# A change to a kernel

A Trainium2 kernel in raw Bass. Each change is traced through the code before it is run; then its result is given, and at the end why.

## The inputs

From the reference program:

~~~python
kernel_name = 'mk_flamingo_gated_d2_seqx_r2_a54e1a'
~~~

The reference program's inputs, by name, type and shape:

~~~text
x: float32 [8, 224, 512]
ctx_1024: float32 [8, 750, 512]
mask_BxSxS2_bf1: bool [8, 224, 750]
g_xattn: float32 [2]
g_ffn: float32 [2]
L0_xattn_Wq: float32 [512, 512]
L0_xattn_Wk: float32 [512, 512]
L0_xattn_Wv: float32 [512, 512]
L0_xattn_Wo: float32 [512, 512]
L0_ffn_w1: float32 [2048, 512]
L0_ffn_conv_w: float32 [2048, 1, 3]
L0_ffn_conv_b: float32 [2048]
L0_ffn_w2: float32 [512, 2048]
L1_xattn_Wq: float32 [512, 512]
L1_xattn_Wkv: float32 [512, 1024]
L1_xattn_Wo: float32 [512, 512]
L1_ffn_w_gate: float32 [1408, 512]
L1_ffn_w_up: float32 [1408, 512]
L1_ffn_w_down: float32 [512, 1408]
~~~

## The kernel

This version passes the check below. Parts that the changes do not touch are left out, as marked.

~~~python
from contextlib import ExitStack
import concourse.bass as bass
from concourse import mybir
F32 = mybir.dt.float32
BF16 = mybir.dt.bfloat16
I32 = mybir.dt.int32
U8 = mybir.dt.uint8
ALU = mybir.AluOpType
ACT = mybir.ActivationFunctionType
AX = mybir.AxisListType
P = 128
B, S, D, M = 8, 224, 512, 750
HALF = S // 2
KC = D // P
# ... lines 15 to 28 left out
        self.before = self.base + self.k
# ... lines 30 to 48 left out
class Item:
    def __init__(self, index, parity, last=None):
        self.index, self.parity, self.number = index, parity, last
    def __add__(self, n):
        if self.number is not None:
            return Item(self.index + n, (self.parity + n) % 2, self.number + n)
        return Item(self.index + n, (self.parity + n) % 2)
    def __eq__(self, other):
        return self.number is not None and self.number == other.number
    def exists(self):
        return self.number is None or 0 <= self.number < B
def cross_attention(nc, tag, x_in, x_out, ctx_t, ctx_parts, weights, gate, masks, H, fp4_weights=None):
    DK = D // H
    HC = H // KC
    G = HC // 2
    GROUPS = H // G
    VW = 2 * DK + 1
    scale = float(DK) ** -0.5
    stacked = DK == 32
    H2 = H // 2
    def quarter_units(q, b):
        kq = b + 1 if q < 3 else b + 2
        cc = (q + 1) % KC
        units = []
        if q == 3 and (b + 2).exists():
            units += [("X", 0, b + 2), ("X", 1, b + 2)]
        maxima = []
        if q == 2 and (b + 1).exists():
            maxima = [("M", 0, b + 1)]
        if q == 0 and b.exists() and b.number != 0 and stacked:
            maxima = [("M", 1, b)]
        chunk = [("K", (cc, 0), kq), ("K", (cc, 1), kq), ("Q", cc, kq)] if kq.exists() else []
# ... lines 81 to 89 stand in the diff
        return units
    def last_unit(q, b):
        return [("M", 1, b + 1)] if q == 3 and (b + 1).exists() and not stacked else []
    def slots_of(q, b):
        units = quarter_units(q, b)
        use = (2, 0) if len(units) <= 2 * HC else (2, 0, 1, 3)
        open_slots = sorted(4 * j + k for j in range(HC) for k in use)
        slots = [[] for _ in range(4 * HC)]
        at = [open_slots[i * len(open_slots) // len(units)] for i in range(len(units))]
        if q == 0 and not stacked and units and units[-1][0] == "V":
# ... lines 100 to 107 stand in the diff
    def prologue_steps(b):
        steps = [("X", 0, b), ("X", 1, b)]
        for cc in range(KC):
            steps += [("K", (cc, 0), b), ("K", (cc, 1), b), ("Q", cc, b)]
        for h in range(H):
            steps += [("heads", h, b)]
            steps += [("V", j, b) for j in range(NJ) if j * H // NJ == h]
            if h in (H2, H2 + 1):
                steps += [("X", h - H2, b + 1)]
            if h == H2 + 1:
                steps += [("M", 0, b)]
        return steps + [("M", 1, b), ("K", (0, 0), b + 1), ("K", (0, 1), b + 1), ("Q", 0, b + 1)]
    with ExitStack() as ctx:
        def sb(name, shape, dt):
            return ctx.enter_context(nc.sbuf_tensor(f"{tag}_{name}", shape, dt))
        def pb(name, shape):
            return ctx.enter_context(nc.psum_tensor(f"{tag}_{name}", shape, F32))
        sems = []
# ... lines 126 to 128 left out
        q_dram = nc.dram_tensor(f"{tag}_q", (KC, 2, P, S), BF16, kind="Internal").ap()
        k_dram = nc.dram_tensor(f"{tag}_k", (KC, 2, P, M), BF16, kind="Internal").ap()
        w_sb = sb("w", [P, 4, 2, KC, D], BF16)
        if stacked:
# ... lines 133 to 141 left out
        xin = sb("xin", [HALF, 2, D], F32)
        xn = sb("xn", [HALF, 2, D], F32)
        xnT = sb("xnT", [P, 2, KC, S], BF16)
        stats = sb("stats", [HALF, 2, 6], F32)
        mv = sb("mv", [HALF, 2, 2], F32)
        root = sb("root", [HALF, 7, 2], F32)
# ... lines 148 to 150 left out
        o32 = sb("o32", [P, 2 if stacked else 1, 2, D], F32)
# ... lines 152 to 181 left out
        def maxima_banks(b, h, s):
            return (sm, psum[:, 0:2, :], psum[:, 2:4, :])[(2 * h + s) % 3] if b.number == 0 else sm
# ... lines 184 to 192 left out
        if stacked:
# ... lines 194 to 197 left out
        xn_ready = sem("xn_ready")
# ... lines 199 to 249 left out
        if stacked:
# ... lines 251 to 257 left out
        def _(sp):
# ... lines 259 to 265 left out
            units = Units(pairs=pairs)
            def value(v):
                return v if isinstance(v, int) else sp.snap(v)
# ... lines 269 to 273 left out
                    parts_saved[kh], 16)
            def load_parts(b, kh):
                at = 0 if b.number == 0 else value(b.index)
                sp.dma_start(chl[:, :, :, kh * MK:(kh + 1) * MK].rearrange("p t c m -> p (t c) m"),
                             ctx_parts[bass.ds(at, 1), kh:kh + 1, :, :, :, :].rearrange(
                                 "o k p t c m -> p (o k t c) m")).then_inc(parts_in[kh], 16)
            def load_ctx(b, kh):
                if not stacked:
                    load_parts(b, kh)
                    return
                at = 0 if b.number == 0 else value(b.index)
                if not (b.number == 0 and kh == 0):
                    sp.wait_ge(ctx_split, value(b.index * 2 + kh))
                    settle()
                sp.dma_start(c32[:, :, :], ctx_t[bass.ds(at, 1), :, :, kh * MK:(kh + 1) * MK].rearrange(
                    "o p c m -> p (o c) m")).then_inc(ctx_in, 16)
                if not (b.number == 0 and kh == 0):
                    save_parts(at if kh == 1 else value(b.index - 1), 1 - kh)
            def load_x(b):
# ... lines 293 to 300 stand in the diff
            def load_masks(b):
                if not masks:
                    return
                if b.number == 0:
                    at = 0
                else:
                    at, turned = value(b.index), value(b.index * 2)
                    sp.wait_ge(mask_ready, turned)
                    settle()
                sp.dma_start(mask8[:, :, :], masks[0][bass.ds(at, 1), :, :].rearrange(
                    "o (s p) m -> p (o s) m", s=2)).then_inc(mask_in, 16)
                sp.dma_start(maskT8[:, :, :], masks[1][bass.ds(at, 1), :, :].rearrange(
                    "o (j p) s -> p (o j) s", j=NJ)).then_inc(maskT_in, 16)
            def load_residual(b):
                at, sent = value(b.index), value(b.index * 32 + 1)
                sp.wait_ge(out_sent, sent)
                settle()
                sp.dma_start(xo[:, :, :], x_in[bass.ds(at, 1), :, :, :].rearrange(
                    "o s p d -> p (o s) d")).then_inc(xres_in, 16)
            def store(b, s, n_done):
                at, n_done = value(b.index), value(n_done)
# ... lines 322 to 325 left out
            def regroup(b, cc, n_done, sent, tmp, dram, stack, width, parts):
                sp.wait_ge(unit_done, n_done)
                sp.dma_start(dram[cc].rearrange("a p n -> p a n"), tmp[:, cc % 2, :, :]).then_inc(sent, 16)
                n_used = value((b.index - 1) * H + (cc + 1) * HC)
                n_sent = value((b.index * KC + cc + 1) * 16)
                if b.number is None or b.number >= 2:
# ... lines 332 to 334 left out
                for (row, col), part in zip(((0, 0), (32, 0), (64, 0)) if stacked else ((0, 0), (64, 0), (0, 8)), parts):
                    c0 = col + cc * HC
                    sp.dma_start(stack[row:row + DK, b.parity, c0 * width:(c0 + HC) * width].rearrange(
                        "p (h n) -> p h n", h=HC), dram[cc, part].rearrange(
                        "(h p) n -> p h n", h=HC)).then_inc(st_in[cc], 16)
            def move_maxima(b, g, n_done):
                sp.wait_ge(unit_done, n_done)
                for part in range(3):
                    c0 = (0 if stacked else 8) + g * H2
# ... lines 344 to 346 left out
            def after_unit(unit):
                kind, k, b = unit
                n = units.next()
                if kind == "K" and k[1] == 1:
                    regroup(b, k[0], value(n), k_sent, k_tmp, k_dram, k_st, M, (0, 1, 0))
                elif kind == "Q":
                    regroup(b, k, value(n), q_sent, q_tmp, q_dram, q_st, S, (0, 0, 1))
                elif kind == "M":
                    move_maxima(b, k, n)
                elif kind == "OP":
# ... lines 357 to 360 left out
            def weight_pieces(q, b, unit):
                m = 4 * b.number + q - 2
                if unit[0] == "K" and unit[1][1] == 1 and 1 <= m <= FP4_PIECES:
                    sp.wait_ge(f_rounded, m + 1)
                    sp.dma_start(fp4_weights[m - 1][1], fw[:, (m - 1) % 2, :]).then_inc(fw_sent, 16)
                if unit[0] == "Q" and 1 <= m < FP4_PIECES - 1:
                    sp.wait_ge(fw_sent, m * 16)
                    load_weight_piece(m + 1)
            def prologue(b):
                load_x(b + 1)
                if fp4_weights:
                    for m in range(2):
                        load_weight_piece(m)
                if stacked:
                    load_ctx(b + 1, 0)
                for step in prologue_steps(b):
                    if step[0] == "heads":
                        if step[1] == 0:
                            load_masks(b + 1)
                        continue
                    if stacked and step == ("M", 1, b):
                        load_ctx(b + 1, 1)
                    n = after_unit(step)
                    if not stacked and step[0] == "V" and step[1] in (NJ // 2 - 1, NJ - 1):
                        sp.wait_ge(unit_done, n)
                        load_ctx(b + 1, step[1] * 2 // NJ)
            def quarter(q, b):
# ... lines 388 to 395 stand in the diff
                    save_parts(B - 1, 1)
                if q == 0 and (b + -1).exists():
                    load_residual(b + -1)
                for unit in quarter_units(q, b) + last_unit(q, b):
# ... lines 400 to 406 stand in the diff
                            load_ctx(b + 2, 0)
                        if unit[:2] == ("V", NJ - 1):
                            sp.wait_ge(unit_done, value(n))
                            settle()
                            load_ctx(b + 2, 1)
            sp.sem_inc(out_sent, 1)
            row = Item(0, 0, 0)
            load_x(row)
            load_ctx(row, 0)
            load_weights()
            load_ctx(row, 1)
            load_masks(row)
            sp.wait_ge(w_hi, 4)
            sp.wait_ge(w_lo, 4)
            def enter(i):
                units.enter_loop(i)
            def leave():
                units.leave_loop()
            walk(sp.Fori, quarter, prologue, enter, leave, pairs)
            sp.wait_ge(out_sent, B * 2 * 16 + 1)
            if stacked:
                for kh in range(2):
                    sp.wait_ge(parts_saved[kh], B * 16)
            if fp4_weights:
                sp.wait_ge(fw_sent, FP4_PIECES * 16)
        @block.gpsimd
        def _(pool):
            chain = Chain(pool, pool_own)
            chain.link(nc.gpsimd.memset(ident[:, :], 0.0))
            nc.gpsimd.affine_select(out=ident[:, :], in_=ident[:, :], compare_op=ALU.not_equal, fill=1.0, base=0,
                                    pattern=[[-1, P]], channel_multiplier=1).then_inc(preset, 1)
            nc.gpsimd.memset(root[:, 4, :], EPS)
            nc.gpsimd.memset(root[:, 5, :], -0.5)
            chain.link(nc.gpsimd.memset(root[:, 6, :], 1.5))
            nc.gpsimd.memset(v_st[:, :, :, :, DK:DK + 1], 1.0).then_inc(preset, 1)
            def row_roots(b):
# ... lines 443 to 449 stand in the diff
                for n in range(2):
                    chain.link(nc.gpsimd.tensor_tensor(t, y, y, ALU.mult))
                    chain.link(nc.gpsimd.tensor_tensor(t, t, half_v, ALU.mult))
                    chain.link(nc.gpsimd.tensor_tensor(t, t, three_halves, ALU.add))
                    ins = nc.gpsimd.tensor_tensor(y, y, t, ALU.mult)
                    if n == 0:
                        chain.link(ins)
                ins.then_inc(roots, 1)
            row_roots(Item(0, 0, 0))
            pool.wait_ge(preset, 2)
            pool.wait_ge(w_hi, 4)
            pool.wait_ge(w_lo, 4)
            ones = k_st[m_row:m_row + 3, :, 0:16 * M] if stacked else k_st[m_row:m_row + 3, :, 8 * M:16 * M]
            nc.gpsimd.memset(ones, 1.0).then_inc(preset, 1)
            if masks:
                pool.wait_ge(preset, 3)
                nc.gpsimd.tensor_copy(ident_b[:, :], ident[:, :]).then_inc(preset, 1)
            def prologue(b):
                pool.wait_ge(preset, 4 if masks else 3)
                row_roots(b + 1)
# ... lines 470 to 476 stand in the diff
                        if not (b.number == 0 and h < 2):
                            pool.wait_ge(pv_done, hd - 1)
                        for n in range(3):
                            cols = slice(n * 2 * S, (n + 1) * 2 * S)
                            ins = nc.gpsimd.tensor_tensor(p_hl[0:MC, h % 2, 1, cols], p32[0:MC, h % 2, cols],
                                                          p_hl[0:MC, h % 2, 0, cols], ALU.subtract)
                        ins.then_inc(plo_done, 1)
                if fp4_weights and b.number is None:
                    round_weights(q, b)
            def round_weights(q, b):
                par = q % 2
                pool.wait_ge(f_scaled, b.index * 4 + q - 1)
                halves = [slice(n * FP4_COLS // 2, (n + 1) * FP4_COLS // 2) for n in range(2)]
                for op in (ALU.add, ALU.subtract):
                    for cols in halves:
                        ins = nc.gpsimd.tensor_tensor(ft[:, cols], ft[:, cols], fw[:, par, cols], op)
                    chain.link(ins)
                for cols in halves:
# ... lines 495 to 500 left out
        def _(act):
            units = Units()
# ... lines 503 to 510 left out
            def split_ctx(b, kh, after):
                if not stacked:
                    return
                if after is not None:
                    act.wait_ge(unit_mm, after)
                act.wait_ge(ctx_in, (b.index * 2 + kh + 1) * 16)
                if b.number != 0:
                    act.wait_ge(parts_saved[kh], b.index * 16)
                nc.scalar.activation(chl[:, 0, :, kh * MK:(kh + 1) * MK], c32[:, :, :], ACT.Copy).then_inc(ctx_hi, 1)
            def mask_bias(b):
                if masks:
                    act.wait_ge(mask_in, (b.index + 1) * 16)
                    if b.number is None or b.number >= 2:
# ... lines 524 to 526 left out
            def mask_bias_t(b):
                if masks:
                    act.wait_ge(maskT_in, (b.index + 1) * 16)
                    if b.number is None or b.number >= 2:
# ... lines 531 to 533 left out
            def unit_hi_part(unit):
                kind, k, b = unit
                if unit[:2] == ("K", (0, 0)) and (b.number == 1 or not stacked and b.number != 0):
                    split_ctx(b, 1, None)
                n = units.next()
                bank = units.bank()
                if kind == "OP":
                    return
                act.wait_ge(unit_mm, n)
                if kind == "K":
                    cc, kh = k
                    if b.number is None or b.number > 0 or cc >= 2:
# ... lines 546 to 548 left out
                elif kind == "Q":
                    ins = nc.scalar.activation(q_tmp[:, k % 2, 0, :], bank[:, 0:S], ACT.Copy)
                elif kind == "V":
                    if k == 0 and (b.number is None or b.number >= 2):
# ... lines 553 to 555 left out
                elif kind == "X":
                    ins = nc.scalar.activation(xnT[:, 0, :, k * HALF:(k + 1) * HALF],
                                               bank[:, 0:KC * HALF].rearrange("p (c s) -> p c s", c=KC), ACT.Copy)
                elif kind == "M":
                    if b.number is None or b.number > 0:
# ... lines 561 to 565 left out
            def exponentials(b, h):
# ... lines 567 to 569 left out
                early = b.number == 0 and h < 2
# ... lines 571 to 574 left out
            def exponentials_hi(b, h):
# ... lines 576 to 578 left out
                if not (b.number == 0 and h < 2):
                    act.wait_ge(pv_done, hd - 1)
                nc.scalar.activation(p_hl[0:MC, par, 0, :], p32[0:MC, par, :], ACT.Copy).then_inc(phi_done, 1)
            def prologue(b):
                split_ctx(b, 0, None)
                split_weights()
                split_ctx(b, 1, None)
                for step in prologue_steps(b):
                    if step[0] == "heads":
                        if step[1] == 0:
                            mask_bias(b)
                            mask_bias_t(b)
                        continue
                    if step == ("M", 1, b):
                        split_ctx(b + 1, 0, units.k)
                    unit_hi_part(step)
                mask_bias(b + 1)
            def quarter(q, b):
                if q == 3 and not stacked and (b + 2).exists():
                    split_ctx(b + 2, 0, units.base + units.k)
                if q == 1 and (b + 1).exists():
                    mask_bias_t(b + 1)
                slots = slots_of(q, b)
                def unit_step(unit):
# ... lines 603 to 609 stand in the diff
                        unit_step(unit)
                    if b.exists():
                        exponentials(b, q * HC + j)
                    for unit in slots[4 * j + 1]:
                        unit_step(unit)
                    if b.exists():
                        exponentials_hi(b, q * HC + j)
                    for k in (2, 3):
                        for unit in slots[4 * j + k]:
                            unit_step(unit)
                if q == 3 and (b + 2).exists():
                    mask_bias(b + 2)
                for unit in last_unit(q, b):
                    unit_hi_part(unit)
            walk(act.Fori, quarter, prologue, units.enter_loop, units.leave_loop)
        @block.vector
        def _(dve):
            own = Chain(dve, dve_own)
            link = Linker(nc, own)
            units = Units()
            his = Units(UBODY - 2)
            def split_weights():
                for n in range(4):
# ... lines 633 to 635 left out
                    nc.vector.tensor_tensor(hl[:, 1, :], stage, hl[:, 0, :], ALU.subtract).then_inc(w_lo, 1)
            def row_moments(b):
                dve.wait_ge(x_in_s, (b.index + 1) * 16)
                for s in range(2):
                    link(nc.vector.bn_stats(stats[:, s, :], xin[:, s, :]))
                nc.vector.memset(bearer[:, :], 0.0)
                nc.vector.bn_aggr(mv[:, 0, :], stats[:, 0, :])
                nc.vector.bn_aggr(mv[:, 1, :], stats[:, 1, :]).then_inc(moments, 1)
            def half_moments(b, s):
                if s == 0:
                    dve.wait_ge(x_in_s, (b.index + 1) * 16)
                link(nc.vector.bn_stats(stats[:, s, :], xin[:, s, :]))
                if s == 0:
                    return
                nc.vector.memset(bearer[:, :], 0.0)
                nc.vector.bn_aggr(mv[:, 0, :], stats[:, 0, :])
                nc.vector.bn_aggr(mv[:, 1, :], stats[:, 1, :]).then_inc(moments, 1)
            def half_normalised(b, s):
                if s == 0:
# ... lines 655 to 668 stand in the diff
                cols = slice(kh * MK, (kh + 1) * MK)
                dve.wait_ge(ctx_hi, b.index * 2 + kh + 1)
                nc.vector.tensor_tensor(chl[:, 1, :, cols], c32[:, :, :], chl[:, 0, :, cols],
                                        ALU.subtract).then_inc(ctx_split, 1)
            def split_chunk(b, kh, c):
                cols = slice(kh * MK, (kh + 1) * MK)
                if c == 0:
                    dve.wait_ge(ctx_hi, b.index * 2 + kh + 1)
                ins = nc.vector.tensor_tensor(chl[:, 1, c, cols], c32[:, c, :], chl[:, 0, c, cols], ALU.subtract)
                if c == KC - 1:
                    ins.then_inc(ctx_split, 1)
            def unit_lo_part(unit):
                kind, k, b = unit
                if unit[:2] == ("K", (0, 0)) and (b.number == 1 or not stacked and b.number != 0):
                    split_ctx(b, 1)
                n = units.next()
                bank = units.bank()
                if kind == "OP":
# ... lines 687 to 692 left out
                if kind == "K":
                    cc, kh = k
                    cols = slice(kh * MK, (kh + 1) * MK)
                    ins = nc.vector.tensor_tensor(k_tmp[:, cc % 2, 1, cols], bank[:, 0:MK],
                                                  k_tmp[:, cc % 2, 0, cols], ALU.subtract)
                elif kind == "Q":
                    ins = nc.vector.tensor_tensor(q_tmp[:, k % 2, 1, :], bank[:, 0:S], q_tmp[:, k % 2, 0, :],
                                                  ALU.subtract)
                elif kind == "V":
                    ins = nc.vector.tensor_tensor(v_st[0:MC, b.parity, k, :, DK + 1:VW],
                                                  bank[0:MC, :].rearrange("p (h d) -> p h d", h=H),
                                                  v_st[0:MC, b.parity, k, :, 0:DK], ALU.subtract)
                elif kind == "X":
                    cols = slice(k * HALF, (k + 1) * HALF)
                    ins = nc.vector.tensor_tensor(xnT[:, 1, :, cols],
                                                  bank[:, 0:KC * HALF].rearrange("p (c s) -> p c s", c=KC),
                                                  xnT[:, 0, :, cols], ALU.subtract)
                elif kind == "OT":
                    cols = slice(k * P, min(S, (k + 1) * P))
                    ins = nc.vector.tensor_tensor(oT[:, 1, :, cols], fresh_queries(bank, k), oT[:, 0, :, cols],
                                                  ALU.subtract)
                elif kind == "M":
                    rest = bank[0:H2, 0:S]
                    link(nc.vector.tensor_tensor(rest, rest, m_parts[:, k, 0, :], ALU.subtract))
                    link(nc.vector.tensor_copy(m_parts[:, k, 1, :], rest))
                    ins = nc.vector.tensor_tensor(m_parts[:, k, 2, :], rest, m_parts[:, k, 1, :], ALU.subtract)
                ins.then_inc(unit_done, 1)
            def maximum(b, h, s):
# ... lines 721 to 723 left out
                if masks:
                    if h == 0 and s == 0:
                        dve.wait_ge(mask_ready, b.index * 2 + 1)
                    if b.number is None:
# ... lines 728 to 735 left out
            def weight_step(q, b, at):
                if not fp4_weights or b.number is not None:
# ... lines 738 to 740 left out
                if at == 0:
                    dve.wait_ge(fw_in[par], (b.index * 2 + (q - 2) // 2 + 1) * 16)
                    link(nc.vector.tensor_reduce(f_small[:, :], in_blocks(w), AX.X, ALU.max, apply_absolute_value=True))
# ... lines 744 to 752 left out
            def outputs(b, g):
# ... lines 754 to 758 left out
                dst = o32[:, b.parity if stacked else 0, :, g * G * DK:(g + 1) * G * DK].rearrange("p s (g d) -> p s g d", g=G)
                nc.vector.tensor_tensor(dst, acc[:, :, :, 0:DK], o_rec[:, :, :].unsqueeze(3).broadcast_to(
                    [P, 2, G, DK]), ALU.mult).then_inc(o_done, 1)
            def prologue(b):
                row_moments(b)
                normalise(b)
                split_ctx(b, 0)
                split_weights()
                split_ctx(b, 1)
                dve.wait_ge(gate_ready, 1)
                for step in prologue_steps(b):
                    if step == ("K", (0, 0), b):
                        row_moments(b + 1)
                        normalise(b + 1)
                    if step[0] == "heads":
                        for s in range(2):
                            maximum(b, step[1], s)
                        continue
                    if step == ("M", 1, b):
                        split_ctx(b + 1, 0)
                    unit_lo_part(step)
            def quarter(q, b):
                slots = slots_of(q, b)
# ... lines 782 to 790 stand in the diff
                    if (q, at) in NORMALISED:
                        half_normalised(b + 2, NORMALISED[q, at])
                for j in range(HC):
                    h = q * HC + j
                    if q == 3 and j == 0 and not stacked and (b + 2).exists():
                        split_ctx(b + 2, 0)
# ... lines 797 to 805 stand in the diff
                    next_context(2 * j)
                    if (h - 1) % G == 0:
# ... lines 808 to 815 stand in the diff
                        maximum(b + 1, h, 1)
                    weight_step(q, b, 2 * j + 1)
                    next_context(2 * j + 1)
                    for unit in slots[4 * j + 3]:
                        unit_step(unit)
# ... lines 821 to 829 stand in the diff
                his.enter_loop(i)
            def leave():
                own.leave_loop(PAIRS)
                units.leave_loop()
                his.leave_loop()
            if fp4_weights:
                dve.sem_inc(f_rounded, 1)
            LINKS = LINKS_PER_ROW + (4 * 6 if fp4_weights else 0)
            walk(dve.Fori, quarter, prologue, enter, leave)
        @block.tensor
        def _(pe):
            units = Units()
            pe.sem_inc(st_ready, H)
            pe.wait_ge(preset, 2)
            pe.wait_ge(w_lo, 4)
            def project(out, w_n, w_cols, moving, m_cols, moving_is_w=False):
                for c in range(KC):
                    for n, (a, t) in enumerate(SPLIT_TERMS):
                        if moving_is_w:
                            lhs, rhs = moving[:, a, c, m_cols], w_sb[:, w_n, t, c, w_cols]
                        else:
                            lhs, rhs = w_sb[:, w_n, a, c, w_cols], moving[:, t, c, m_cols]
                        ins = nc.tensor.matmul(out, lhs, rhs, start=(c == 0 and n == 0),
                                               stop=(c == KC - 1 and n == 2))
                return ins
            def unit_products(unit):
                kind, k, b = unit
                n = units.next()
                bank = units.bank()
                if kind in ("K", "V"):
                    kh = k[1] if kind == "K" else k * 2 // NJ
                    if stacked:
# ... lines 862 to 869 stand in the diff
                    pe.wait_ge(sm_done, (b.index * H + (k + 1) * H2) * 2)
                if kind == "OP" and k == 0:
                    pe.wait_ge(unit_done, n - 1)
                elif not (isinstance(n, int) and n <= 2):
                    pe.wait_ge(unit_done, n - 2)
                if kind == "K":
                    cc, kh = k
                    ins = project(bank[:, 0:MK], 1, slice(cc * P, (cc + 1) * P), chl,
                                  slice(kh * MK, (kh + 1) * MK))
                elif kind == "Q":
                    ins = project(bank[:, 0:S], 0, slice(k * P, (k + 1) * P), xnT, slice(0, S))
                elif kind == "V":
                    ins = project(bank[0:MC, :], 2, slice(0, D), chl, slice(k * MC, (k + 1) * MC), True)
                elif kind == "OP":
                    ins = project(bank[0:HALF, :], 3, slice(0, D), oT, slice(k * HALF, (k + 1) * HALF), True)
                elif kind == "M":
                    for s in range(2):
                        ins = nc.tensor.transpose(bank[0:H2, s * HALF:(s + 1) * HALF],
                                                  nm[:, s, k * H2:(k + 1) * H2], ident[0:HALF, 0:HALF])
                elif kind == "X":
                    for c in range(KC):
                        ins = nc.tensor.transpose(bank[:, c * HALF:(c + 1) * HALF], xn[:, k, c * P:(c + 1) * P],
                                                  ident[0:HALF, 0:HALF])
                else:
                    t = o32[:, b.parity if stacked else 0, :, :]
# ... lines 895 to 898 left out
            def scores_t(b, h):
                hd = b.index * H + h
                if h % HC == 0:
                    pe.wait_ge(st_in[h // HC], (b.index + 1) * (N_ST_DMA * 16))
# ... lines 903 to 906 left out
                if not (b.number == 0 and h == 0):
# ... lines 908 to 918 left out
            def scores(b, h, s):
                if h % HC == 0 and s == 0:
                    pe.wait_ge(st_in[h // HC], (b.index + 1) * (N_ST_DMA * 16))
                n = (b.index * H + h) * 2 + s
                sm_ = maxima_banks(b, h, s)
                if b.number != 0:
# ... lines 925 to 934 left out
            def values(b, h):
# ... lines 936 to 938 left out
                if h % G == 0 and not (b.number == 0 and h == 0):
# ... lines 940 to 958 left out
            def quarter(q, b):
                slots = slots_of(q, b)
                for j in range(HC):
                    h = q * HC + j
                    for unit in slots[4 * j]:
                        unit_products(unit)
                    if b.exists():
# ... lines 966 to 968 left out
                    if (b + 1).exists():
                        scores(b + 1, h, 0)
                    if h < 2 and (b + -1).exists():
                        values(b + -1, H - 2 + h)
                    elif h >= 2 and b.exists():
# ... lines 974 to 976 left out
                    if (b + 1).exists():
# ... lines 978 to 982 left out
            walk(pe.Fori, quarter, prologue, units.enter_loop, units.leave_loop, 0 if stacked else PAIRS)
# ... lines 984 to 988 left out
def bit_ffn(nc, tag, x_in, x_out, w1T, conv_w, conv_b, w2T, gate, old_sems):
# ... lines 990 to 995 left out
    with ExitStack() as ctx:
# ... lines 997 to 1016 left out
        xin = sb("xin", [HALF, 2, D], F32)
        xn = sb("xn", [HALF, 2, D], F32)
        xq = sb("xq", [HALF, 2, D], BF16)
        stats = sb("stats", [HALF, 2, 6], F32)
        mv = sb("mv", [HALF, 2, 2], F32)
        root = sb("root", [HALF, 7, 2], F32)
# ... lines 1023 to 1058 left out
        xn_ready, xq_ready, xT_ready, xqT_ready, dB_mm, dB_ready = (
            sem("xn_ready"), sem("xq_ready"), sem("xT_ready"), sem("xqT_ready"), sem("dB_mm"), sem("dB_ready"))
# ... lines 1061 to 1093 left out
        def _(sp):
            sp.dma_start(xin[:, :, :], x_in[0:1, :, :, :].rearrange("o s p d -> p (o s) d")).then_inc(x_in_s, 16)
# ... lines 1096 to 1104 left out
            sp.wait_ge(xn_ready, 1)
            sp.dma_start(xin[:, :, :], x_in[1:2, :, :, :].rearrange("o s p d -> p (o s) d")).then_inc(x_in_s, 16)
            sp.sem_inc(out_sent, 1)
            sp.sem_inc(y_ready, 1)
            def turn(b, par):
# ... lines 1110 to 1114 left out
                if in_range(b + 2):
                    sp.wait_ge(xn_ready, b + 2)
                    sp.sem_inc(sp_steps, 1)
                    sp.dma_start(xin[:, :, :], x_in[bass.ds(b + 2, 1), :, :, :].rearrange(
# ... lines 1119 to 1134 left out
        def _(pool):
# ... lines 1136 to 1146 left out
            nc.gpsimd.memset(root[:, 4, :], EPS)
            nc.gpsimd.memset(root[:, 5, :], -0.5)
            own.link(nc.gpsimd.memset(root[:, 6, :], 1.5))
# ... lines 1150 to 1152 left out
            def row_roots(b):
                v, y, r, half_v, eps, minus_half, three_halves = (root[:, k, :] for k in range(7))
                pool.wait_ge(moments, b + 1)
                if not (isinstance(b, int) and b == 0):
                    pool.wait_ge(xn_ready, b)
                own.link(nc.gpsimd.tensor_tensor(v, mv[:, :, 1], eps, ALU.add))
# ... lines 1159 to 1270 left out
        def _(dve):
            own = Chain(dve, dve_own)
            link = Linker(nc, own)
            def row_moments(b):
                dve.wait_ge(x_in_s, (b + 1) * 16)
                for s in range(2):
                    link(nc.vector.bn_stats(stats[:, s, :], xin[:, s, :]))
                nc.vector.memset(bearer[:, :], 0.0)
                nc.vector.bn_aggr(mv[:, 0, :], stats[:, 0, :])
                nc.vector.bn_aggr(mv[:, 1, :], stats[:, 1, :]).then_inc(moments, 1)
            def normalise(b):
                dve.wait_ge(roots, b + 1)
                for s in range(2):
                    ins = nc.vector.tensor_scalar(xn[:, s, :], xin[:, s, :], mv[:, s, 0:1], root[:, 1, s:s + 1],
                                                  ALU.subtract, ALU.mult)
                ins.then_inc(xn_ready, 1)
            def input_maxima(b):
                dve.wait_ge(xn_ready, b + 1)
                link(nc.vector.tensor_reduce(amax[:, :], xn[:, :, :], AX.X, ALU.max, apply_absolute_value=True))
# ... lines 1290 to 1292 left out
            def scale_input(b):
                for s in range(2):
                    ins = nc.vector.tensor_scalar(xn[:, s, :], xn[:, s, :], inv[:, s:s + 1], ROUND,
                                                  ALU.mult, ALU.add)
                link(ins)
            def round_input(b):
                nc.vector.tensor_scalar(xq[:, :, :], xn[:, :, :], -ROUND, None, ALU.add).then_inc(xq_ready, 1)
            PREPARE = {1: row_moments, 2: normalise, 3: input_maxima, 4: scale_input, 5: round_input}
# ... lines 1301 to 1319 left out
            link(nc.vector.tensor_reduce(part_sums[:, 0, 0:16], w32[:, 0, 0:W // 4].rearrange(
                "p (a b) -> p a b", a=16), AX.X, ALU.add, apply_absolute_value=True))
            dve.wait_ge(abs_ready, 3)
            link(nc.vector.tensor_copy(part_sums[:, 0, 16:17], part_sums[:, 0, 0:1]))
            nc.vector.tensor_reduce(w_sum[:, 0:1], part_sums[:, 0, 1:20], AX.X, ALU.add).then_inc(sums_ready, 1)
# ... lines 1325 to 1340 left out
            def row_scales(b):
                dve.wait_ge(hmT_ready, b + 1)
                link(nc.vector.tensor_reduce(hmax[:, :], hmT_ps[0:HALF, 0:2 * P].rearrange(
                    "p (s u) -> p s u", s=2), AX.X, ALU.max))
# ... lines 1345 to 1352 left out
            def row_maxima(b, par, at, c0, c1):
                dve.wait_ge(h_ready, b * NG + c1 // GC)
                return nc.vector.tensor_reduce(hm[:, at, :], h[:, par, c0:c1, :].rearrange(
                    "p c s -> p s c"), AX.X, ALU.max, apply_absolute_value=True)
# ... lines 1357 to 1368 left out
            def turn(b, par):
                if in_range(b):
                    dve.wait_ge(dB_ready, b + 1)
                for g in range(NG):
# ... lines 1373 to 1385 left out
                    if isinstance(b, int) and b == 0:
                        if g in (0, 1):
                            quantise_w1(2 * g + 4)
                        if g == 6:
                            dve.wait_ge(abs_ready, 7)
                            nc.vector.tensor_reduce(w_sum[:, 1:2], part_sums[:, 1, 16:20], AX.X,
# ... lines 1392 to 1512 left out
def fp4_divide(link, src, scales, small, t, floor):
    nv = link.nc.vector
    blocks = [src.shape[0], src.shape[1] // 16, 16]
    link(nv.tensor_reduce(small, in_blocks(src), AX.X, ALU.max, apply_absolute_value=True))
# ... lines 1517 to 1529 left out
def fp4_ffn(nc, tag, x_in, x_out, w_gate, w_up, w_down, gate):
# ... lines 1531 to 1538 left out
    with ExitStack() as ctx:
# ... lines 1540 to 1552 left out
        xin = sb("xin", [P, D], F32)
        xn = sb("xn", [P, D], F32)
# ... lines 1555 to 1561 left out
        mv = sb("mv", [P, 2], F32)
        root = sb("root", [P, 7], F32)
# ... lines 1564 to 1584 left out
        xn_ready, x_scaled, xq_ready = sem("xn_ready"), sem("x_scaled"), sem("xq_ready")
# ... lines 1586 to 1630 left out
        def _(sp):
            sp.dma_start(xin[:, :], x_in[0, :, :]).then_inc(x_in_s, 16)
# ... lines 1633 to 1637 left out
            for t in (1, 2, 3):
                sp.wait_ge(xn_ready, t)
                sp.dma_start(xin[:, :], x_in[t, :, :]).then_inc(x_in_s, 16)
            sp.sem_inc(out_sent, 1)
            def turn(t, par):
# ... lines 1643 to 1647 left out
                if in_range(t + 4):
                    sp.wait_ge(xn_ready, t + 4)
                    sp.sem_inc(sp_steps, 1)
                    sp.dma_start(xin[:, :], x_in[bass.ds(t + 4, 1), :, :].rearrange(
# ... lines 1652 to 1665 left out
        def _(pool):
# ... lines 1667 to 1671 left out
            nc.gpsimd.memset(root[:, 4:5], EPS)
            nc.gpsimd.memset(root[:, 5:6], -0.5)
            own.link(nc.gpsimd.memset(root[:, 6:7], 1.5))
            def x_root(t):
                v, y, r, half_v, eps, minus_half, three_halves = (root[:, k:k + 1] for k in range(7))
                pool.wait_ge(moments, t + 1)
                if not (number_known(t) and t == 0):
                    pool.wait_ge(xn_ready, t)
                own.link(nc.gpsimd.tensor_tensor(v, mv[:, 1:2], eps, ALU.add))
# ... lines 1681 to 1690 left out
            def x_round(t):
                pool.wait_ge(x_scaled, t + 1)
                own.link(nc.gpsimd.tensor_tensor(xt[:, :], xt[:, :], xp[:, :], ALU.add))
                own.link(nc.gpsimd.tensor_tensor(xt[:, :], xt[:, :], xp[:, :], ALU.subtract))
# ... lines 1695 to 1697 left out
            def h_round(t, par):
                pool.wait_ge(h_scaled, t + 1)
                pieces = [slice(c0, c0 + w) for c0, w in GROUPS]
                for op in (ALU.add, ALU.subtract):
# ... lines 1702 to 1760 left out
        def _(dve):
            own = Chain(dve, dve_own)
            link = Linker(nc, own)
            def w_lo(n):
                k = blocks_before[n]
                for src, dst in weight_blocks(n):
                    dve.wait_ge(wt_hi, k + 1)
                    nc.vector.tensor_tensor(dst(1), w_banks[k % 4][:, 0:len(src) * P], dst(0),
                                            ALU.subtract).then_inc(wt_done, 1)
                    k += 1
            def x_moments(t):
                dve.wait_ge(x_in_s, (t + 1) * 16)
                link(nc.vector.bn_stats(stats[:, :], xin[:, :]))
                nc.vector.memset(bearer[:, :], 0.0)
                nc.vector.bn_aggr(mv[:, :], stats[:, :]).then_inc(moments, 1)
            def x_normalise(t):
                dve.wait_ge(roots, t + 1)
                nc.vector.tensor_scalar(xn[:, :], xin[:, :], mv[:, 0:1], root[:, 1:2], ALU.subtract,
                                        ALU.mult).then_inc(xn_ready, 1)
            def x_scale(t):
                dve.wait_ge(xn_ready, t + 1)
                if not (number_known(t) and t == 0):
                    dve.wait_ge(xq_ready, t)
                fp4_scale(link, xn[:, :], x_scales[:, :], x_small[:, :], xp[:, :], xt[:, :], 1e-12).then_inc(x_scaled, 1)
            def x_lo(t):
                dve.wait_ge(tb_hi, x_use(t - 2))
                nc.vector.tensor_tensor(xqT[:, 1, :, :].rearrange("p c s -> p (c s)"), tb[:, :],
                                        xqT[:, 0, :, :].rearrange("p c s -> p (c s)"),
                                        ALU.subtract).then_inc(tb_done, 1)
# ... lines 1790 to 1804 left out
            def h_lo(t, g):
                f0, m = TR[g]
                dve.wait_ge(tb_hi, h_use(t + 1, g))
                nc.vector.tensor_tensor(hqT[:, 1, f0:f0 + m, :].rearrange("p c s -> p (c s)"), tb[:, 0:m * P],
                                        hqT[:, 0, f0:f0 + m, :].rearrange("p c s -> p (c s)"),
                                        ALU.subtract).then_inc(tb_done, 1)
# ... lines 1811 to 1918 left out
def program(nc, x, ctx_t, mask, mask_t, g_xattn, g_ffn, Wq0T, Wk0T, Wv0T, Wo0T, w1T, conv_w, conv_b, w2T,
            Wq1, Wkv1, Wo1, w_gate, w_up, w_down, out):
    x1, x2, x3 = (nc.dram_tensor(f"x{n}", (B, 2, HALF, D), F32, kind="Internal").ap() for n in (1, 2, 3))
    ctx_parts = nc.dram_tensor("ctx_parts", (B, 2, P, 2, KC, MK), BF16, kind="Internal").ap()
# ... lines 1923 to 1925 left out
    rounded = [nc.dram_tensor(f"rounded{n}", tuple(w.shape), F32, kind="Internal").ap() for n, w in enumerate(raw)]
# ... lines 1927 to 1932 left out
def kernel(x, ctx_1024, mask_BxSxS2_bf1, g_xattn, g_ffn, L0_xattn_Wq, L0_xattn_Wk, L0_xattn_Wv, L0_xattn_Wo,
# ... lines 1934 to 1963 left out
    args = [nc.dram_tensor(f"in_{k}", a.shape, mybir.dt.from_np(a.dtype), kind="ExternalInput").ap()
            for k, a in arrays.items()]
    out = nc.dram_tensor("out", (B, 2, HALF, D), F32, kind="ExternalOutput").ap()
# ... lines 1967 to 1969 left out
~~~

## The check

Each version is built for the chip and then run in the instruction-level simulator with its race detector on. The run must end, and the outputs must be finite and agree with the reference within bounds. A version can fail by a data race, a semaphore race, a deadlock, NaN or inf, wrong values, a read of memory that it has not written, or a refusal by the build. The simulator fills memory that was never written with NaN and refuses most reads of bytes that still belong to an earlier tile.

## Change 1, to the kernel above

~~~diff
--- before.py
+++ after.py
@@ -81,9 +81,10 @@
         if q == 1 and (b + -1).exists():
             units += [("OT", 0, b + -1), ("OT", 1, b + -1)] + chunk + [("OP", 0, b + -1), ("OP", 1, b + -1)]
         else:
-            if stacked and q == 3:
-                chunk = [chunk[0], chunk[2], chunk[1]] if chunk else []
-            units += chunk[:1] + maxima + chunk[1:] if stacked else maxima + chunk
+            if stacked and q == 3 and chunk:
+                units = chunk[:1] + units + [chunk[2], chunk[1]]
+            else:
+                units += chunk[:1] + maxima + chunk[1:] if stacked else maxima + chunk
         if (b + 1).exists():
             turn = ((0, 1, 2), (3,), (4, 5), ()) if stacked else ((0, 1), (2,), (3, 4, 5), ())
             units += [("V", j, b + 1) for j in turn[q]]
@@ -100,8 +101,8 @@
             at = [0, 1, 3, 6, 7][5 - len(units):]
         if units and units[0][0] == "OT" and not stacked:
             at[:2] = [0, 1]
-        if units and units[0][0] == "X" and stacked:
-            at = [1, 2, 4, 6, 8]
+        if stacked and q == 3 and units:
+            at = [1, 2, 4, 6, 9]
         for slot, u in zip(at, units):
             slots[slot].append(u)
         return slots
@@ -293,8 +294,8 @@
                 if b.number == 0:
                     at = 0
                 else:
-                    at = value(b.index)
-                    sp.wait_ge(xn_ready, at)
+                    at, n_turned = value(b.index), value(b.index * 2)
+                    sp.wait_ge(xn_ready, n_turned)
                     settle()
                 sp.dma_start(xin[:, :, :], x_in[bass.ds(at, 1), :, :, :].rearrange(
                     "o s p d -> p (o s) d")).then_inc(x_in_s, 16)
@@ -388,8 +389,9 @@
                 if q == 1 and stacked and (b + 2).exists():
                     load_ctx(b + 2, 0)
                     load_x(b + 2)
+                if q == 0 and not stacked and (b + 2).exists():
+                    load_x(b + 2)
                 if q == 2 and not stacked and (b + 2).exists():
-                    load_x(b + 2)
                     load_masks(b + 2)
                 if q == 1 and stacked and b.number == B - 2:
                     sp.wait_ge(ctx_split, 2 * B)
@@ -400,7 +402,7 @@
                     n = after_unit(unit)
                     if fp4_weights:
                         weight_pieces(q, b, unit)
-                    if stacked and unit[:2] == ("K", (KC - 1, 1)) and (b + 2).exists():
+                    if stacked and unit[:2] == ("Q", KC - 1) and (b + 2).exists():
                         load_ctx(b + 2, 1)
                     if not stacked and q == 2 and (b + 2).exists():
                         if unit[:2] == ("K", (KC - 1, 1)):
@@ -443,7 +445,7 @@
                 v, y, t, half_v, eps, minus_half, three_halves = (root[:, k, :] for k in range(7))
                 pool.wait_ge(moments, b.index + 1)
                 if b.number != 0:
-                    pool.wait_ge(xn_ready, b.index)
+                    pool.wait_ge(xn_ready, b.index * 2)
                 chain.link(nc.gpsimd.tensor_tensor(v, mv[:, :, 1], eps, ALU.add))
                 nc.gpsimd.tensor_tensor(y, v, minus_half, ALU.pow)
                 chain.link(nc.gpsimd.tensor_tensor(half_v, v, minus_half, ALU.mult))
@@ -470,7 +472,7 @@
             def quarter(q, b):
                 if b.exists():
                     for h in range(q * HC, (q + 1) * HC):
-                        if h == 2 * HC + HC // 2 and (b + 2).exists():
+                        if h == 2 * HC + 1 and (b + 2).exists():
                             row_roots(b + 2)
                         hd = b.index * H + h
                         pool.wait_ge(phi_done, hd + 1)
@@ -603,7 +605,7 @@
                     unit_hi_part(unit)
                     if stacked and unit[:2] == ("K", (KC - 1, 1)) and (b + 2).exists():
                         split_ctx(b + 2, 0, None)
-                    if stacked and unit[:2] == ("X", 0):
+                    if stacked and unit[:2] == ("K", (0, 0)) and (b + 2).exists():
                         split_ctx(b + 2, 1, None)
                 for j in range(HC):
                     for unit in slots[4 * j]:
@@ -655,14 +657,12 @@
                     dve.wait_ge(roots, b.index + 1)
                 ins = nc.vector.tensor_scalar(xn[:, s, :], xin[:, s, :], mv[:, s, 0:1], root[:, 1, s:s + 1],
                                               ALU.subtract, ALU.mult)
-                if s == 1:
-                    ins.then_inc(xn_ready, 1)
+                ins.then_inc(xn_ready, 1)
             def normalise(b):
                 dve.wait_ge(roots, b.index + 1)
                 for s in range(2):
-                    ins = nc.vector.tensor_scalar(xn[:, s, :], xin[:, s, :], mv[:, s, 0:1], root[:, 1, s:s + 1],
-                                                  ALU.subtract, ALU.mult)
-                ins.then_inc(xn_ready, 1)
+                    nc.vector.tensor_scalar(xn[:, s, :], xin[:, s, :], mv[:, s, 0:1], root[:, 1, s:s + 1],
+                                            ALU.subtract, ALU.mult).then_inc(xn_ready, 1)
             def split_ctx(b, kh):
                 if not stacked:
                     return
@@ -782,9 +782,9 @@
                 def unit_step(unit):
                     unit_lo_part(unit)
                 def next_context(at):
-                    if not stacked or not (b + 2).exists():
+                    if not (b + 2).exists():
                         return
-                    for kh, c in CHUNKS.get((q, at), []):
+                    for kh, c in CHUNKS.get((q, at), []) if stacked else []:
                         split_chunk(b + 2, kh, c)
                     if (q, at) in MOMENTS:
                         half_moments(b + 2, MOMENTS[q, at])
@@ -797,9 +797,6 @@
                     for k in (0, 1):
                         for unit in slots[4 * j + k]:
                             unit_step(unit)
-                    preparing = q == 2 and not stacked and (b + 2).exists()
-                    if preparing and j == HC - 1:
-                        normalise(b + 2)
                     if (b + 1).exists():
                         maximum(b + 1, h, 0)
                     weight_step(q, b, 2 * j)
@@ -808,8 +805,6 @@
                         row, done = (b, h - 2) if h >= 2 else (b + -1, H - 2 + h)
                         if row.exists():
                             outputs(row, done // G)
-                    if preparing and j == (HC - 2) // 2:
-                        row_moments(b + 2)
                     for unit in slots[4 * j + 2]:
                         unit_step(unit)
                     if (b + 1).exists():
@@ -821,9 +816,9 @@
                 for unit in last_unit(q, b):
                     unit_lo_part(unit)
             CHUNKS = {(2, 3): [(0, 0), (0, 1)], (2, 4): [(0, 2), (0, 3)],
-                      (3, 1): [(1, 0), (1, 1)], (3, 3): [(1, 2), (1, 3)]}
-            MOMENTS = {(2, 0): 0, (2, 1): 1}
-            NORMALISED = {(2, 6): 0, (2, 7): 1}
+                      (3, 1): [(1, 0), (1, 1)], (3, 2): [(1, 2), (1, 3)]}
+            MOMENTS = {(2, 0): 0, (2, 1): 1} if stacked else {(0, 3): 0, (1, 3): 1}
+            NORMALISED = {(2, 5): 0, (2, 7): 1} if stacked else {(2, 2): 0, (2, 3): 1}
             def enter(i):
                 own.enter_loop(i, 2 * LINKS)
                 units.enter_loop(i)
@@ -862,8 +857,8 @@
                         pe.wait_ge(ctx_split, b.index * 2 + kh + 1)
                     else:
                         pe.wait_ge(parts_in[kh], (b.index + 1) * 16)
-                if kind == "X" and k == 0:
-                    pe.wait_ge(xn_ready, b.index + 1)
+                if kind == "X":
+                    pe.wait_ge(xn_ready, b.index * 2 + k + 1)
                 if kind == "OT" and k == 0:
                     pe.wait_ge(o_done, (b.index + 1) * GROUPS)
                 if kind == "M":
~~~

### Trace

1. Hunks in order.
 - `quarter_units`: for stacked q 3, the order becomes K(0,0), X0, X1, Q0, K(0,1).
 - `slots_of`: stacked q 3 uses [1, 2, 4, 6, 9].
 - `load_x`: waits `xn_ready` at 2*index.
 - SP `quarter`: the non-stacked `load_x(b + 2)` moves from q 2 to q 0.
 - SP: the stacked `load_ctx(b + 2, 1)` follows Q(3) instead of K(3,1).
 - `row_roots`: waits `xn_ready` at 2*index.
 - Pool `quarter`: the roots are taken at h = 2*HC + 1.
 - ACT: `split_ctx(b + 2, 1)` follows K(0,0).
 - `half_normalised` and `normalise`: `xn_ready` is incremented once per half.
 - `next_context`: opened to the non-stacked case.
 - DVE: the non-stacked `row_moments` and `normalise` blocks are removed.
 - Tables: `CHUNKS`, `MOMENTS` and `NORMALISED` change.
 - PE: X waits `b.index * 2 + k + 1`.

2. Sizes. `stacked = DK == 32` gives H = 16, HC = 4. The other form stacks parts at rows 0 and 64, so DK = 64, H = 8, HC = 2. `next_context(2 * j)` and `2 * j + 1` reach at = 0..7 when stacked and 0..3 otherwise. The keys (0,3), (1,3), (2,2), (2,3) are all reached.

3. Are all `xn_ready` counts doubled? Row 0 leaves 2 and row 1 leaves 4. `load_x` of row 1 waits 2, and of row 2 waits 4. `row_roots` of row 2 waits 4. X0 and X1 of row 2 wait 5 and 6. The waits in `bit_ffn` and `fp4_ffn` are on their own semaphores. Only DVE increments it, so the counts agree.

4. Stacked q 3, slots. Row 0 gives five units and five places. Row 6 has an empty chunk and `maxima` empty, so `units` is empty and the guard `and units` skips the table. All engines take numbers from the same function, so numbering stays common.

5. Stacked context, row b+2. DVE splits kh 0 at (2,3) and (2,4), before q 3. PE K(0,0) in slot 1 waits `ctx_split` at index*2+1, so it is fed. SP's `load_ctx(b + 2, 1)` waits for the same count, then loads `c32`. ACT takes K(0,0) and then waits `ctx_in` at (index*2+2)*16. Its write to `chl` kh 1 follows the `unit_mm` waits of K(3,1) and V(4), V(5) of row b+1 in q 2, the last readers. DVE writes the lo part at (3,1) and (3,2), that is j 0 and j 1. K(0,1) is in slot 9, j 2, and PE waits `ctx_split` at index*2+2. No cycle appears.

6. Stacked roots. Moments finish at (2,1), in h = 8. Pool reaches `row_roots` at h = 9 after the product for h = 8. DVE first needs `roots` at (2,5), in h = 10. Pool's h = 8 step needs `phi_done` for 8 and `pv_done` for 6, neither of which needs DVE past (2,5). The second half at (2,7) reads `root` and `mv`; the next overwrite waits for both halves through `b.index * 2`, which protects them.

7. Non-stacked data order. `load_x` of row 2 in q 0 of row 0 waits 4, so both halves of row 1 have left `xin`. `mv` is rewritten at (1,3), after DVE itself waited on the `roots` that consumed the old value. `xn` is rewritten in q 2, after DVE handled X units of the row before, which came behind their matmuls. Buffers are sound for rows that exist.

8. Which quarters lie inside the hardware loop, where `number` is None and `exists()` is always true? The body of `walk` is left out. `round_weights` runs only for `b.number is None` and waits `f_scaled` at `b.index * 4 + q - 1`. The first piece needs count 1, so the first looped quarter is row 0, q 2. `m = 4 * b.number + q - 2` agrees, giving piece 0 there. A body is a pair of rows (`own.enter_loop(i, 2 * LINKS)`), so the loop covers (0,2) up to (2*PAIRS, 1).

9. The value of PAIRS is not printed. With PAIRS = 2 the last looped row is 4, and row 4+2 = 6 exists. With PAIRS = 3 the last looped quarters are q 0 and q 1 of row 6. Before the change the DVE, ACT and Pool uses of b+2 stood in q 2 and q 3 only, which suits a loop ending at (6,1). The three FFN weights share the looped pieces, 8*PAIRS of them. Equal pieces from three equal weights would want a multiple of 3, hence 24 and PAIRS = 3. This is inference, since `FP4_PIECES` is unseen.

10. Does stacked SP contradict that? Its q 1 already has `load_x(b + 2)` and `b.number == B - 2`. The latter must fire at (6,1), so there SP has a known number. SP takes its own `pairs`, and `weight_pieces` does arithmetic on `b.number`, so SP is unrolled at least with fp4 weights. DVE calls `walk` without that argument and uses `own.leave_loop(PAIRS)`. The stacked SP line therefore says nothing against a DVE loop reaching row 6.

11. Following PAIRS = 3, non-stacked, i = 2. At (q 0, j 1) of row 6, `next_context(3)` sees `number` None, so the `exists()` guard is open. `half_moments(b + 2, 0)` executes `dve.wait_ge(x_in_s, (b.index + 1) * 16)` with index 8, value 144. Rows 0..7 supply 8*16 = 128. An unrolled SP has `(b + 2).exists()` false for row 8 and never loads it. DVE then stops for ever, PE and SP stop on `unit_done`, and ACT on `unit_mm`. A looped SP would instead fetch row 8 of `x_in`, which holds 8 rows.

12. Do the remaining parts of this path matter? `LINKS` stays equal per row: two links from `half_moments` replace two from `row_moments`. The Pool trigger at h = 5 is unchanged for HC = 2 and lies in q 2, so it has no row 8.

13. Weighing. The stacked edits and doubled counts close. The risk is the move of row b+2 work into q 0 and q 1 under a guard that cannot be false in the loop. The printed counts place the loop start at q 2, and the likely trip count brings row 6 inside. The forecast is a hang of DVE on `x_in_s`; with two pairs instead, the version would be expected to pass.

Verdict before the run: it deadlocks (chance of passing: 46 in 100).

### Result

The version failed with a data race.

~~~text
RaceCondition: Single-core race (core 0)
READ(a0_xnT) without proper synchronization with prior op WRITE(a0_xnT) which is Activation instruction #83, but this READ is only synchronized with Activation instructions through #82.
Prior Instruction I-1627 : ACT Activation wait:S[a0_unit_mm]>=R[Activation_tmp_1624] out=[dt.bfloat16@a0_xnT_set+112:[[1792, 128], [224, 4], [1, 112]]] in=[dt.float32@a0_psum_set+3072:[[4096, 128], [1, 448]], 0, 1, 0] func=ActivationFunctionType.Copy  update:S[a0_unit_hi]++1
Current Instruction I-4825 :  PE Matmult wait:S[a0_unit_done]>=45 out=[dt.float32@a0_psum_set+3584:[[4096, 128], [1, 224]]] in=[dt.bfloat16@a0_xnT_set:[[1792, 128], [1, 224]], dt.bfloat16@a0_w_set:[[16384, 128], [1, 128]]] start_tensor_calc=True stop_tensor_calc=False tile_size=(128, 128) tile_position=(0, 0) 
~~~

## Trying a fix

PE `Q` unit 47 waits `unit_done` >= 45, but its immediate predecessor, X1, is unit 46. The prologue has 27 units and quarters 0 to 2 of row 0 add 6, 4 and 6, so K(0,0), X0, X1, Q0 are 44 to 47. Activation #83 writes X1's half at `xnT_set+112`; the Q product reads all of `xnT`. The new order in `quarter_units` sets this off: K(0,0) used to stand between X1 and Q0, so `n - 2` covered X1. The repair needs `n - 1` for the stacked Q0, as OP0 has; waiting on PE keeps the new order. Other Q units read an older `xnT`. Step 11 found a second fault: `MOMENTS` (0,3) likely waits 144 for row 8, where 128 arrive. Its moments go to q 2, outside row 6's likely looped quarters; the early load stays.

~~~diff
--- before.py
+++ after.py
@@ -818,5 +818,5 @@
             CHUNKS = {(2, 3): [(0, 0), (0, 1)], (2, 4): [(0, 2), (0, 3)],
                       (3, 1): [(1, 0), (1, 1)], (3, 2): [(1, 2), (1, 3)]}
-            MOMENTS = {(2, 0): 0, (2, 1): 1} if stacked else {(0, 3): 0, (1, 3): 1}
+            MOMENTS = {(2, 0): 0, (2, 1): 1}
             NORMALISED = {(2, 5): 0, (2, 7): 1} if stacked else {(2, 2): 0, (2, 3): 1}
             def enter(i):
@@ -864,5 +864,5 @@
                 if kind == "M":
                     pe.wait_ge(sm_done, (b.index * H + (k + 1) * H2) * 2)
-                if kind == "OP" and k == 0:
+                if kind == "OP" and k == 0 or stacked and kind == "Q" and k == 0:
                     pe.wait_ge(unit_done, n - 1)
                 elif not (isinstance(n, int) and n <= 2):
~~~

Count 46 arrives only after DVE has consumed X1's high part, so both halves are in place. DVE serves X1 in slot 4, before anything that needs Q0 in slot 6, so no cycle arises. Non-stacked moments end at (2,1), before the roots at h = 5 and the first use at (2,2), with two links per row still. The left-out loop bounds and waits remain the risk; a pass is likelier than not. Chance of passing: 77 in 100.

The patched version passed the check.

The run confirms that the two edits together pass; it was not run on a chip. The Q0 wait cures the race, but also binds the two prologue Q0 units, whose X1 lies at least three units back. The second edit gives up the change's early non-stacked moments and rests on a guess at the left-out `walk` and `PAIRS`. No run tested it alone, so neither the hang nor the need for that edit is proven.

## Why change 1 failed

A wait for `unit_done >= n - 2` orders a unit's products after the copies out of PSUM of every unit up to two back. By itself it does not cover the copies of the direct predecessor. Before the change K(0,0) stood between X1 and Q0, and that place in the order was the protection. The rule comes from the code's own waits and agrees with the Trainium skill's architecture page: engines run independently, and unsynchronised access to the same memory is a real hazard. A chip could multiply stale `xnT` values; slot spacing may often hide it (not run).

The trace in hindsight. Step 4 is true but stopped short: "numbering stays common" checks that engines agree on numbers, not what each number protects. Step 5 then followed only the context buffers through the new order, and no step asked what Q0 reads. The tacit assumption was that `n - 2` still covered X1, although step 1 had already listed X1 directly before Q0.

Step 6 credits `b.index * 2` with protecting `mv` as well. That wait protects `root`; `mv` is rewritten by DVE itself, behind the `dve_own` wait that `link` adds after `bn_stats`, which covers its own reads, and Pool's read is covered by `roots`.

Step 13's "The stacked edits and doubled counts close" is therefore false for the stacked edits. The hang of steps 9 to 11 rests on an inferred `PAIRS` and is not shown: the failing run stopped earlier, in `a0`. The patched version passes with the moments in q 2, where row 6 has no such step if the inferred loop end is right. That agrees with steps 9 to 11 but does not prove them; the wait repair was not run with the early moments kept.

To carry over. When units guarded by a distance wait such as `unit_done >= n - 2` are reordered, list for each unit whose place or neighbours changed the earlier units whose output it reads. Here the fault came from moving K(0,0) away from between X1 and Q0. Recount whether each producer is at least that distance back, or whether another wait covers it.
